# A change to a kernel

A Trainium2 kernel in Tile for eight cores. Each change is traced through the code before it is run; then its result is given, and at the end why.

## The inputs

From the reference program:

~~~python
kernel_name = 'mk_seq_preln_d1_jaxref_r8_e559d8'
~~~

The reference program's inputs, by name, type and shape, before any split over the cores:

~~~text
L0_attn_x: bfloat16 [4, 512, 256]
L0_attn_Wq: bfloat16 [256, 256]
L0_attn_Wk: bfloat16 [64, 256]
L0_attn_Wv: bfloat16 [64, 256]
L0_attn_Wo: bfloat16 [256, 256]
L0_ffn_gate_w: bfloat16 [32, 256]
L0_ffn_w_gate_up: bfloat16 [32, 256, 352]
L0_ffn_w_down: bfloat16 [32, 176, 256]
L0_ffn_ws_gate_up: bfloat16 [256, 704]
L0_ffn_ws_down: bfloat16 [352, 256]
~~~

## The kernel

This version passes the check below. Parts that the changes do not touch are left out, as marked.

~~~python
import numpy as np
from concourse import mybir
import concourse.bass as bass
F32 = mybir.dt.float32
F16 = mybir.dt.float16
BF16 = mybir.dt.bfloat16
ALU = mybir.AluOpType
ACTF = mybir.ActivationFunctionType
AX = mybir.AxisListType
BIG = 100.0
EPS = 1e-5
def input_shard_spec():
    allc = ("core_a", "core_b", "hbm")
    return {
        "L0_attn_x": (("core_a", "core_b"), None, None),
        "L0_ffn_w_gate_up": (allc, None, None),
        "L0_ffn_w_down": (allc, None, None),
    }
def _rope_table():
    inv = 1.0 / 10000.0 ** (np.arange(0, 16, 2, dtype=np.float32) / 16)
    t = np.arange(512, dtype=np.float32)
    f = np.einsum("i,j->ij", t, inv.astype(np.float32)).astype(np.float32)
    c, s = np.cos(f), np.sin(f)
    return np.concatenate([c, c, -s, s], axis=-1).astype(np.float32)
def kernel(tc, ins, outs):
# ... lines 26 to 28 left out
    groups = [list(range(8))]
# ... lines 30 to 35 left out
    c_iota = nc.inline_tensor(np.tile(np.repeat(np.arange(48, dtype=np.float32) - BIG, 4), (128, 1)).astype(np.float16), name="ciota")
# ... lines 37 to 43 left out
    with tc.sbuf_pool(name="sb", bufs=1) as sb, tc.sbuf_pool(name="wk", bufs=2) as wk, \
            tc.psum_pool(name="ps", bufs=1) as ps:
        def pbig():
            return ps.tile([128, 1024], F32, name="pbig", tag="big", bufs=2)
        def psm(dt=F32):
            return ps.tile([128, 512 if dt == F32 else 1024], dt, name="psm" + str(dt)[-3:], tag="sm", bufs=3)
        def ptr(dt=F32):
            return ps.tile([128, 512 if dt == F32 else 1024], dt, name="ptr" + str(dt)[-3:], tag="sm", bufs=3)
        def pacc(dt=F32):
            return ps.tile([128, 512 if dt == F32 else 1024], dt, name="pacc" + str(dt)[-3:], tag="acc", bufs=1)
        idp = sb.tile([128, 256], BF16, name="idp")
        eye2 = sb.tile([128, 2, 288], F16, name="eye2")
        idbf = idp[:, 0:128]
        xa = sb.tile([128, 4, 256], BF16, name="xa")
        wkv = sb.tile([128, 256], BF16, name="wkv")
        wq = sb.tile([128, 2, 256], BF16, name="wq")
        rope = sb.tile([128, 4, 32], F32, name="rope")
        id16 = sb.tile([128, 128], F16, name="id16")
        qpad = sb.tile([128, 2, 8, 2, 64], F16, name="qpad")
        kpad = sb.tile([128, 4, 4, 64], F16, name="kpad")
        vaug = sb.tile([128, 4, 4, 33], F16, name="vaug")
        kt = sb.tile([128, 2, 512], F16, name="kt")
        ones = sb.tile([128, 512], BF16, name="ones")
        warm = sb.tile([128, 4], F32, name="warm")
        mhalf = sb.tile([128, 4], F32, name="mhalf")
        z16 = sb.tile([128, 256], F16, name="z16")
        wt = sb.tile([128, 2, 384], BF16, name="wt")
        xt = sb.tile([128, 2, 512], BF16, name="xt")
        rows = sb.tile([128, 7, 128], F16, name="rows")
        rowt = sb.tile([128, 7, 128], F16, name="rowt")
        ropo = sb.tile([128, 2, 32], F32, name="ropo")
        yv = sb.tile([128, 4, 64], F32, name="yv")
        yq = sb.tile([128, 2, 128], F32, name="yq")
        v32 = sb.tile([128, 4, 64], F32, name="v32")
        qta = sb.tile([128, 8, 256], F16, name="qta")
# ... lines 79 to 84 left out
        wop = sb.tile([128, 2, 2, 128], BF16, name="wop")
        late = []
        def lload(dst, src):
            late.append(nc.sync.dma_start(out=dst, in_=src))
        wo = sb.tile([128, 2, 256], BF16, name="wo")
        lload(wo[:], ins["L0_attn_Wo"][:, :].rearrange("(c p) f -> p c f", p=128))
        gw = sb.tile([32, 256], BF16, name="gw")
        lload(gw[:], ins["L0_ffn_gate_w"][:, :])
        trio = sb.tile([128, 256], F16, name="trio")
        lload(trio[:], c_tri[:, :])
        iota = sb.tile([128, 192], F16, name="iota")
        lload(iota[:], c_iota[:, :])
        iotap = sb.tile([128, 1], F32, name="iotap")
        lload(iotap[:], c_iotap[:, :])
        emt = sb.tile([64, 2048], F16, name="emt")
        lload(emt[:], c_em[:, :])
        wsg = sb.tile([128, 2, 704], BF16, name="wsg")
        lload(wsg[:], ins["L0_ffn_ws_gate_up"][:, :].rearrange("(c p) f -> p c f", p=128))
        wsd = sb.tile([88, 4, 256], BF16, name="wsd")
        lload(wsd[:], ins["L0_ffn_ws_down"][:, :].rearrange("(c p) f -> p c f", p=88))
        wgu = sb.tile([128, 4, 2, 352], BF16, name="wgu")
        lload(wgu[:], ins["L0_ffn_w_gate_up"][:, :, :].rearrange("e (c p) f -> p (e c) f", p=128))
        wdn = sb.tile([88, 4, 2, 256], BF16, name="wdn")
        lload(wdn[:], ins["L0_ffn_w_down"][:, :, :].rearrange("e (c p) f -> p (e c) f", p=88))
        def lntail(st, n, pre):
            mv = sb.tile([128, n, 2], F32, name=pre + "mv")
            rs = sb.tile([128, n], F32, name=pre + "rs")
            nm = sb.tile([128, n], F32, name=pre + "nm")
            ve = sb.tile([128, n], F32, name=pre + "ve")
            for j in range(n):
                nc.vector.bn_aggr(mv[:, j, :], st[:, j, :])
            nc.vector.tensor_scalar(ve[:], mv[:, :, 1], EPS, None, ALU.add)
            nc.gpsimd.tensor_tensor(rs[:], ve[:], mhalf[:, 0:n], ALU.pow)
            nc.vector.tensor_scalar(nm[:], mv[:, :, 0], -1.0, None, ALU.mult)
            return nm, rs
        def lnstats(src, n, pre):
            st = sb.tile([128, n, 6], F32, name=pre + "st")
            for j in range(n):
                nc.vector.bn_stats(st[:, j, :], src[:, j, :])
            return lntail(st, n, pre)
        ET = mybir.EngineType
        with tc.manual_schedule(engines={ET.PE, ET.DVE, ET.Activation, ET.Pool}):
# ... lines 127 to 145 left out
            st1 = sb.tile([128, 4, 6], F32, name="l1st")
# ... lines 147 to 165 left out
            mv = sb.tile([128, 4, 2], F32, name="l1mv")
            rs = sb.tile([128, 4], F32, name="l1rs")
            ve = sb.tile([128, 4], F32, name="l1ve")
# ... lines 169 to 206 left out
            nc.gpsimd.tensor_tensor(rope[:], rope[:], rs[:].unsqueeze(2).to_broadcast([128, 4, 32]), ALU.mult)
            for j in range(2):
                for c in range(2):
                    nc.gpsimd.tensor_copy(wop[:, j, c, :].rearrange("p (i u d) -> p i u d", i=4, u=2),
                                          wo[:, j, c * 128:(c + 1) * 128].rearrange("p (u i d) -> p i u d", u=2, i=4))
            nc.vector.tensor_copy(ropo[:], rope[:, bass.ds(vh_ * 2, 2), :])
            def rope_apply(eng, y, tab, n, nh, pre, mid=None):
                t1 = sb.tile([128, n, nh, 16], F32, name=pre + "t1")
                t2 = sb.tile([128, n, nh, 16], F32, name=pre + "t2")
                bc = lambda ap: ap.unsqueeze(2).to_broadcast([128, n, nh, ap.shape[-1]])
                eng.tensor_tensor(t2[:, :, :, 0:8], y[:, :, :, 8:16], bc(tab[:, :, 16:24]), ALU.mult)
                eng.tensor_tensor(t2[:, :, :, 8:16], y[:, :, :, 0:8], bc(tab[:, :, 24:32]), ALU.mult)
                eng.tensor_tensor(t1[:], y, bc(tab[:, :, 0:16]), ALU.mult)
                if mid is not None:
                    mid()
                eng.tensor_tensor(t1[:], t1[:], t2[:], ALU.add)
                return t1
# ... lines 224 to 239 left out
            nc.scalar.copy(kt[:], pv)
            def qtrans(bb, cp):
                p = pbig()[:].bitcast(F16) if bb >= 2 else psm(F16)
                pv = p[:, 0:512].rearrange("p (b t) -> p b t", b=2)
                for b in range(2):
                    for j in range(2):
                        nc.tensor.transpose(pv[:, b, j * 128:(j + 1) * 128], qpad[:, j, bb * 2 + b, :, :].rearrange("p a b -> p (a b)"), id16[:])
                cp(qta[:, bb * 2:bb * 2 + 2, :], pv)
# ... lines 248 to 257 left out
        for d in late:
            tc.add_manual_dep(d.ins, bns[0].ins.name, mybir.DependencyInfo(mybir.DependencyClass.Sync, mybir.DependencyReason.DATA), reason="load later")
        qtb = sb.tile([128, 8, 256], F16, name="qtb")
        osb = sb.tile([128, 2, 256], F32, name="osb")
        ohl = sb.tile([128, 2, 2, 256], F16, name="ohl")
        ot = sb.tile([128, 2, 2, 256], F16, name="ot")
        def smax(b, n):
            j, u = n // 2, n % 2
            r = slice(u * 64, u * 64 + 64)
            p = psm()
            nc.tensor.matmul(p[:], lhsT=qta[r, b, j * 128:(j + 1) * 128], rhs=kt[r, b // 4, :], start=True, stop=True)
            nc.vector.tensor_reduce(qpad[:, j, b, u, 48:49], p[:], AX.X, ALU.max, negate=True)
        def qtr(b, tp):
            for j in range(2):
                nc.tensor.transpose(tp[:, j * 128:(j + 1) * 128], qpad[:, j, b, :, :].rearrange("p a b -> p (a b)"), id16[:])
            nc.scalar.copy(qtb[:, b, :], tp)
        def stm(b, u):
            r = slice(u * 64, u * 64 + 64)
            p = pbig()
            for k in range(4):
                nc.tensor.matmul(p[:, k * 256:(k + 1) * 256], lhsT=kt[r, b // 4, k * 128:(k + 1) * 128], rhs=qtb[r, b, :], start=True, stop=True)
            return p
        def expo(p):
            pe = wk.tile([128, 4, 256], F16, name="pe", bufs=5)
            nc.scalar.activation(pe[:].rearrange("p k q -> p (k q)"), p[:], ACTF.Exp, scale=0.25)
            return pe
        def pvmm(b, u, pe, acc):
            for j in range(2):
                for k in range(4):
                    nc.tensor.matmul(acc[:, j, b % 2, u, :], lhsT=pe[:, k, j * 128:(j + 1) * 128], rhs=vaug[:, k, 2 * (b // 4) + u, :], start=(k == 0), stop=(k == 3))
        def evac(b0, acc):
            g, i0 = b0 // 4, b0 % 4
            av = acc.rearrange("p j i u d -> p (j i u) d")
            rec = wk.tile([128, 8], F32, name="rec")
            osum = wk.tile([128, 8, 16], F32, name="osum")
            nc.vector.reciprocal(rec[:], av[:, :, 32])
            nc.vector.tensor_reduce(osum[:], av[:, :, 0:32].rearrange("p n (two d) -> p n d two", two=2), AX.X, ALU.add)
            dst = osb[:, :, b0 * 32:b0 * 32 + 64].rearrange("p j (n d) -> p j n d", d=16)
            (nc.gpsimd if b0 < 6 else nc.vector).tensor_tensor(dst, osum[:].rearrange("p (j n) d -> p j n d", j=2),
                                                               rec[:].rearrange("p (j n) -> p j n", j=2).unsqueeze(3).to_broadcast([128, 2, 4, 16]), ALU.mult)
        def otrans(c):
            src = osb[:, :, c * 128:(c + 1) * 128]
            hi = ohl[:, :, 0, c * 128:(c + 1) * 128]
            e1 = nc.gpsimd if c == 0 else nc.vector
            e1.tensor_copy(hi, src)
            e1.tensor_tensor(ohl[:, :, 1, c * 128:(c + 1) * 128], src, hi, ALU.subtract)
            p = ptr(F16)
            pv = p[:, 0:512].rearrange("p (s t) -> p s t", s=2)
            for s_ in range(2):
                for j in range(2):
                    nc.tensor.transpose(pv[:, s_, j * 128:(j + 1) * 128], ohl[:, j, s_, c * 128:(c + 1) * 128], id16[:])
            nc.vector.tensor_copy(ot[:, c, :, :], pv)
        with tc.manual_schedule(engines={ET.PE, ET.DVE, ET.Activation, ET.Pool}):
            smax(0, 0)
            gst = sb.tile([32, 6], F32, name="gst")
            gmv = sb.tile([32, 2], F32, name="gmv")
            gc = sb.tile([32, 256], F32, name="gc")
            ghl = sb.tile([32, 2, 256], F16, name="ghl")
            gcl = sb.tile([128, 2, 32], F16, name="gcl")
            wog = sb.tile([128, 2, 288], F16, name="wog")
            wogl = sb.tile([128, 2, 32], F16, name="wogl")
            nc.vector.bn_stats(gst[:], gw[:])
            nc.vector.bn_aggr(gmv[:], gst[:])
            nc.gpsimd.tensor_tensor(gc[:], gw[:], gmv[:, 0:1].to_broadcast([32, 256]), ALU.subtract)
            nc.gpsimd.tensor_copy(ghl[:, 0, :], gc[:])
            nc.gpsimd.tensor_tensor(ghl[:, 1, :], gc[:], ghl[:, 0, :], ALU.subtract)
            smax(0, 1)
            p = pbig()
            pv = p[:].bitcast(BF16)[:, 0:512].rearrange("p (c n) -> p c n", c=2)
            for c in range(2):
# ... lines 328 to 350 left out
            smax(1, 1)
            st, pe = {}, {}
            for b in range(9):
                if b % 2 == 0 and b < 8:
                    at_ = pacc()
                    tp = at_[:, 264:392].bitcast(F16)
                    acn = at_[:, 0:264].rearrange("p (j i u d) -> p j i u d", j=2, i=2, u=2)
                if b >= 2:
# ... lines 359 to 362 left out
                if b == 7:
                    pe[b - 1, 0] = expo(st[b - 1, 0])
                if b < 8:
                    qtr(b, tp)
                if b >= 1 and b != 7:
                    pe[b - 1, 0] = expo(st[b - 1, 0])
                if b < 7:
                    smax(b + 1, 2)
                if b >= 3 and b % 2 == 1:
                    evac(b - 3, acc)
                if b < 7:
                    smax(b + 1, 3)
                if b < 8:
                    st[b, 1] = stm(b, 1)
                    pe[b, 1] = expo(st[b, 1])
                if b < 6:
                    smax(b + 2, 0)
                if b < 8:
                    st[b, 0] = stm(b, 0)
                if b < 6:
                    smax(b + 2, 1)
                if b == 7:
                    otrans(0)
            pvmm(7, 1, pe[7, 1], acc)
            pvmm(7, 0, pe[7, 0], acc)
            evac(6, acc)
        al = sb.tile([128, 8, 2, 256], F16, name="al")
        al2 = sb.tile([128, 12, 96], F16, name="al2")
        nc.gpsimd.memset(al2[:, 0:4, :], 0.0)
        gm = sb.tile([128, 2, 16], F32, name="gm")
        nc.gpsimd.memset(gm[:], 3.0e38)
        zz = sb.tile([128, 2, 34], F32, name="zz")
        nc.gpsimd.memset(zz[:], 1.0)
        snd = sb.tile([128, 2, 256], F16, name="snd")
        snd2 = sb.tile([128, 96], F16, name="snd2")
        x2 = sb.tile([128, 2, 256], F32, name="x2")
        lg = sb.tile([128, 2, 32], F32, name="lg")
        rs2 = sb.tile([128, 2], F32, name="rs2")
        nmr = sb.tile([128, 2], F32, name="nmr")
        st2 = sb.tile([128, 2, 6], F32, name="st2")
        mv2 = sb.tile([128, 2, 2], F32, name="mv2")
        ve2 = sb.tile([128, 2], F32, name="ve2")
        with tc.manual_schedule(engines={ET.PE, ET.DVE, ET.Activation}):
            px2 = []
            for j in range(2):
# ... lines 408 to 410 left out
                for c in range(2):
                    lx = xt[:, c, bass.ds(ph * 256 + j * 128, 128)]
                    nc.tensor.matmul(o, lhsT=lx, rhs=eye2[:, c, :], start=(c == 0), stop=False)
                    nc.tensor.matmul(p[:, 256:288], lhsT=lx, rhs=gcl[:, c, :], start=False, stop=False)
            otrans(1)
            for j in range(2):
# ... lines 417 to 431 left out
            top = sb.tile([128, 2, 8], F32, name="top")
            gr = sb.tile([128, 2, 16], F32, name="gr")
            keep = sb.tile([128, 2, 8], F32, name="keep")
# ... lines 435 to 439 left out
            msk = sb.tile([128, 2, 32], F32, name="msk")
            nc.vector.tensor_tensor(msk[:].rearrange("p j (g e) -> p (j g) e", g=8), lg[:].rearrange("p j (g e) -> p (j g) e", g=8),
                                    keep[:].rearrange("p j g -> p (j g)").unsqueeze(2).to_broadcast([128, 16, 4]), ALU.mult)
            nmx = sb.tile([128, 2], F32, name="nmx")
# ... lines 444 to 447 left out
            ee = sb.tile([128, 2, 32], F32, name="ee")
            es = sb.tile([128, 2], F32, name="es")
# ... lines 450 to 452 left out
            top2 = sb.tile([128, 2, 8], F32, name="top2")
            er = sb.tile([128, 2, 34], F32, name="er")
# ... lines 455 to 458 left out
            sel = sb.tile([128, 2, 32], F16, name="sel")
            nc.vector.tensor_scalar(sel[:], er[:, :, 0:32], 2.0, None, ALU.is_equal)
            p = pacc()
            nc.tensor.matmul(p[:, 0:64], lhsT=trio[:, 0:128], rhs=sel[:].rearrange("p j e -> p (j e)"), start=True, stop=False)
            nc.tensor.matmul(p[:, 32:64], lhsT=trio[:, 128:256], rhs=sel[:, 0, :], start=False, stop=True)
            nc.tensor.matmul(p[:, 64:96], lhsT=trio[:, 128:256], rhs=sel[:, 0, :], start=True, stop=False)
            nc.tensor.matmul(p[:, 64:96], lhsT=trio[:, 128:256], rhs=sel[:, 1, :], start=False, stop=True)
            nc.vector.scalar_tensor_tensor(snd2[:, 0:64], sel[:].rearrange("p j e -> p (j e)"), -BIG, p[:, 0:64], ALU.mult, ALU.add)
            nc.vector.tensor_copy(snd2[:, 64:96], p[:, 64:96])
        with tc.collective(replica_groups=groups, shared_outs=[al[:], al2[:, 4:12, :]], sems=2) as cc:
            ra, rb = cc.sems
            inc = cc.remote_dma_broadcast_einops(al[:], snd[:], remote_sem=ra, repeat="R p c f -> S p R c f")
            inc2 = cc.remote_dma_broadcast_einops(al2[:, 4:12, :], snd2[:], remote_sem=rb, repeat="R p f -> S p R f")
            cc.wait_inc(ra, inc, acquire=[al[:]])
            cc.wait_inc(rb, inc2, acquire=[al2[:, 4:12, :]])
        at = al[:].rearrange("p r c f -> p (r c) f")
        rec2 = sb.tile([128, 2], F32, name="rec2")
        nc.vector.reciprocal(rec2[:], es[:])
        pw = sb.tile([128, 2, 64], F16, name="pw")
        wtmp = sb.tile([128, 2, 32], F32, name="wtmp")
        for j in range(2):
            nc.vector.tensor_scalar(wtmp[:, j, :], ee[:, j, :], rec2[:, j:j + 1], 16.0, ALU.mult, ALU.mult)
        nc.vector.tensor_tensor(pw[:, :, 32:64], wtmp[:], sel[:], ALU.mult)
        xt16 = sb.tile([128, 2, 256], F16, name="xt16")
        p = ptr(F16)
        pv = p[:, 0:512].rearrange("p (c t) -> p c t", c=2)
        for j in range(2):
            for c in range(2):
                nc.tensor.transpose(pv[:, c, j * 128:(j + 1) * 128], snd[:, j, c * 128:(c + 1) * 128], id16[:])
        nc.scalar.copy(xt16[:], pv)
        sact = sb.tile([88, 4, 256], BF16, name="sact")
        def swiglu(pg, pu, dst, n):
            th = wk.tile([88, 512], F32, name="th")
            a1 = wk.tile([88, 512], F32, name="a1")
            nc.scalar.activation(th[:, 0:n], pg, ACTF.Tanh, scale=0.5)
            nc.vector.scalar_tensor_tensor(a1[:, 0:n], th[:, 0:n], 1.0, pg, ALU.add, ALU.mult)
            nc.vector.scalar_tensor_tensor(dst, a1[:, 0:n], 0.5, pu, ALU.mult, ALU.mult)
        for f2 in range(2):
            p = pbig()
            for half in range(2):
                for f in range(2):
                    col = half * 352 + (f2 * 2 + f) * 88
                    for c in range(2):
                        nc.tensor.matmul(p[0:88, half * 512 + f * 256:half * 512 + (f + 1) * 256], lhsT=wsg[:, c, col:col + 88], rhs=xt16[:, c, :], start=(c == 0), stop=(c == 1))
            swiglu(p[0:88, 0:512], p[0:88, 512:1024], sact[:, f2 * 2:f2 * 2 + 2, :].rearrange("p f t -> p (f t)"), 512)
        def prefix(src, n, pre):
            e1 = sb.tile([128, 14, n], F32, name=pre + "e1")
            e2 = sb.tile([128, 12, n], F32, name=pre + "e2")
            e3 = sb.tile([128, 8, n], F32, name=pre + "e3")
            nc.gpsimd.memset(e1[:, 0:6, :], 0.0)
            nc.gpsimd.memset(e2[:, 0:4, :], 0.0)
            nc.vector.tensor_tensor(e1[:, 6:14, :], src(3, 11), src(2, 10), ALU.add)
            nc.vector.tensor_tensor(e2[:, 4:12, :], e1[:, 6:14, :], e1[:, 4:12, :], ALU.add)
            nc.vector.tensor_tensor(e3[:], e2[:, 4:12, :], e2[:, 0:8, :], ALU.add)
            return e3
        ex = prefix(lambda a_, b_: al2[:, a_:b_, bass.ds(vpid * 4 + 64, 4)], 4, "ex")
        pown = sb.tile([128, 8, 2, 4], F16, name="pown")
        for j in range(2):
            nc.vector.tensor_tensor(pown[:, :, j, :], al2[:, 4:12, bass.ds(vpid * 4 + j * 32, 4)], ex[:], ALU.add)
        dd = sb.tile([128, 16, 192], F16, name="dd")
        po = pown[:].rearrange("p r j e -> p (r j) e")
        for q4 in range(4):
            nc.vector.tensor_tensor(dd[:, q4 * 4:q4 * 4 + 4, :].rearrange("p i (s e) -> p i s e", e=4),
                                    po[:, q4 * 4:q4 * 4 + 4, :].unsqueeze(2).to_broadcast([128, 4, 48, 4]),
                                    iota[:].rearrange("p (s e) -> p s e", e=4).unsqueeze(1).to_broadcast([128, 4, 48, 4]), ALU.is_equal)
        pg0 = psm()
        pg1 = psm()
        for i in range(16):
            for c, pgc in ((0, pg0), (1, pg1)):
                nc.tensor.matmul(pgc[:, 0:192], lhsT=at[:, i, c * 128:(c + 1) * 128], rhs=dd[:, i, :], start=(i == 0), stop=(i == 15))
        xg = sb.tile([128, 2, 192], F16, name="xg")
        nc.vector.tensor_copy(xg[:, 0, :].rearrange("p (e s) -> p s e", e=4), pg0[:, 0:192].rearrange("p (s e) -> p s e", e=4))
        nc.scalar.copy(xg[:, 1, :].rearrange("p (e s) -> p s e", e=4), pg1[:, 0:192].rearrange("p (s e) -> p s e", e=4))
        p = pbig()
        for half in range(2):
            for f in range(2):
                for e in range(4):
                    o = p[0:88, half * 512 + f * 192 + e * 48: half * 512 + f * 192 + e * 48 + 48]
                    col = half * 176 + f * 88
                    for c in range(2):
                        nc.tensor.matmul(o, lhsT=wgu[:, e, c, col:col + 88], rhs=xg[:, c, e * 48:e * 48 + 48], start=(c == 0), stop=(c == 1))
        eact = sb.tile([88, 2, 4, 48], BF16, name="eact")
        swiglu(p[0:88, 0:384], p[0:88, 512:896], eact[:].rearrange("p f e s -> p (f e s)"), 384)
        ysb = sb.tile([128, 2, 256], BF16, name="ysb")
        nc.gpsimd.memset(ysb[:], 0.0)
        p = psm()
        for pr in range(2):
            for sub in range(2):
                for f in range(2):
                    nc.tensor.matmul(p[sub * 64:sub * 64 + 48, pr * 256:(pr + 1) * 256], lhsT=eact[:, f, pr * 2 + sub, :], rhs=wdn[:, pr * 2 + sub, f, :], start=(f == 0), stop=(f == 1))
        nc.vector.tensor_copy(ysb[0:48, :, :].rearrange("p a b -> p (a b)"), p[0:48, :])
        nc.scalar.copy(ysb[64:112, :, :].rearrange("p a b -> p (a b)"), p[64:112, :])
        ya = sb.tile([128, 8, 2, 256], BF16, name="ya")
        with tc.collective(replica_groups=groups, shared_outs=[ya[:]], sems=1) as cc:
            (recv,) = cc.sems
            inc = cc.remote_dma_broadcast_einops(ya[:], ysb[:], remote_sem=recv, repeat="R p c f -> S p R c f")
            cc.wait_inc(recv, inc, acquire=[ya[:]])
        ef = prefix(lambda a_, b_: al2[:, a_:b_, 64:96], 32, "ef")
        nc.vector.tensor_tensor(pw[:, :, 0:32], snd2[:, 0:64].rearrange("p (j e) -> p j e", j=2), ef[:, bass.ds(vpid, 1), :].to_broadcast([128, 2, 32]), ALU.add)
        p = ptr(F16)
        for j in range(2):
            nc.tensor.transpose(p[0:64, j * 128:(j + 1) * 128], pw[:, j, :], id16[:])
        pwt = sb.tile([64, 256], F16, name="pwt")
        nc.vector.tensor_copy(pwt[:], p[0:64, 0:256])
        cm = sb.tile([128, 16, 256], F16, name="cm")
        for q in range(8):
            pb = pbig()
            for a in range(2):
                e = q * 2 + a
                nc.tensor.matmul(pb[:, a * 256:(a + 1) * 256], lhsT=emt[0:32, e * 128:(e + 1) * 128], rhs=pwt[0:32, :], start=True, stop=True)
                nc.tensor.matmul(pb[:, 512 + a * 256:512 + (a + 1) * 256], lhsT=emt[32:64, e * 128:(e + 1) * 128], rhs=pwt[32:64, :], start=True, stop=True)
            wb = wk.tile([128, 512], F16, name="wb")
            nc.scalar.copy(wb[:], pb[:, 512:1024])
            nc.vector.scalar_tensor_tensor(cm[:, q * 2:q * 2 + 2, :].rearrange("p a t -> p (a t)"), pb[:, 0:512], iotap[:, 0:1], wb[:], ALU.is_equal, ALU.mult)
        fin = sb.tile([128, 2, 256], BF16, name="fin")
        fa = sb.tile([128, 2, 8, 256], BF16, name="fa")
        for j in range(2):
            p = pacc() if j == 0 else ptr()
            o = p[:, 0:256]
            for f in range(4):
                nc.tensor.matmul(o, lhsT=sact[:, f, j * 128:(j + 1) * 128], rhs=wsd[:, f, :], start=(f == 0), stop=False)
            for e in range(16):
                nc.tensor.matmul(o, lhsT=cm[:, e, j * 128:(j + 1) * 128], rhs=ya[:, e // 2, e % 2, :], start=False, stop=(e == 15))
            nc.vector.tensor_tensor(fin[:, j, :], o, x2[:, j, :], ALU.add)
        ov = out[:, :, :].rearrange("b (h c p) f -> c p (b h) f", h=2, p=128)
        with tc.collective(replica_groups=groups, shared_outs=[fa[:]], sems=2) as cc:
# ... lines 585 to 587 left out
            for j in range(2):
                cc.wait_inc(cc.sems[j], incs[j], acquire=[fa[:, j, :, :]])
                nc.sync.dma_start(out=ov[j], in_=fa[:, j, :, :])
~~~

## The check

Each version is built for the chip and then run in the instruction-level simulator with its race detector on. The run must end, and the outputs must be finite and agree with the reference within bounds. A version can fail by a data race, a semaphore race, a deadlock, NaN or inf, wrong values, a read of memory that it has not written, or a refusal by the build. The simulator fills memory that was never written with NaN and refuses most reads of bytes that still belong to an earlier tile. Tile gives a tile its slot at its first write; tiles of one tag take their slots in the order in which the code first writes them, while other ready work may be reordered; a deadlock over slots is found when the kernel is built.

## Change 1, to the kernel above

~~~diff
--- before.py
+++ after.py
@@ -204,11 +204,23 @@
                 nc.tensor.matmul(pq[:, j * 256:(j + 1) * 256], lhsT=rowf[:, bass.ds(ph * 256 + j * 128, 128)], rhs=rowf[:, 512:768], start=False, stop=(j == 1))
             pkv = pk[:].rearrange("p (j n) -> p j n", j=4)
             pqv = pq[:].rearrange("p (j n) -> p j n", j=2)
+            gst = sb.tile([32, 6], F32, name="gst")
+            gmv = sb.tile([32, 2], F32, name="gmv")
+            gc = sb.tile([32, 256], F32, name="gc")
+            ghl = sb.tile([32, 2, 256], F16, name="ghl")
+            gcl = sb.tile([128, 2, 32], F16, name="gcl")
+            wog = sb.tile([128, 2, 288], F16, name="wog")
+            wogl = sb.tile([128, 2, 32], F16, name="wogl")
+            nc.vector.bn_stats(gst[:], gw[:])
+            nc.vector.bn_aggr(gmv[:], gst[:])
             nc.gpsimd.tensor_tensor(rope[:], rope[:], rs[:].unsqueeze(2).to_broadcast([128, 4, 32]), ALU.mult)
             for j in range(2):
                 for c in range(2):
                     nc.gpsimd.tensor_copy(wop[:, j, c, :].rearrange("p (i u d) -> p i u d", i=4, u=2),
                                           wo[:, j, c * 128:(c + 1) * 128].rearrange("p (u i d) -> p i u d", u=2, i=4))
+            nc.gpsimd.tensor_tensor(gc[:], gw[:], gmv[:, 0:1].to_broadcast([32, 256]), ALU.subtract)
+            nc.gpsimd.tensor_copy(ghl[:, 0, :], gc[:])
+            nc.gpsimd.tensor_tensor(ghl[:, 1, :], gc[:], ghl[:, 0, :], ALU.subtract)
             nc.vector.tensor_copy(ropo[:], rope[:, bass.ds(vh_ * 2, 2), :])
             def rope_apply(eng, y, tab, n, nh, pre, mid=None):
                 t1 = sb.tile([128, n, nh, 16], F32, name=pre + "t1")
@@ -307,20 +319,24 @@
                 for j in range(2):
                     nc.tensor.transpose(pv[:, s_, j * 128:(j + 1) * 128], ohl[:, j, s_, c * 128:(c + 1) * 128], id16[:])
             nc.vector.tensor_copy(ot[:, c, :, :], pv)
-        with tc.manual_schedule(engines={ET.PE, ET.DVE, ET.Activation, ET.Pool}):
+        al = sb.tile([128, 2, 8, 256], F16, name="al")
+        al2 = sb.tile([128, 12, 96], F16, name="al2")
+        nc.gpsimd.memset(al2[:, 0:4, :], 0.0)
+        gm = sb.tile([128, 2, 16], F32, name="gm")
+        nc.gpsimd.memset(gm[:], 3.0e38)
+        zz = sb.tile([128, 2, 34], F32, name="zz")
+        nc.gpsimd.memset(zz[:], 1.0)
+        snd = sb.tile([128, 2, 256], F16, name="snd")
+        snd2 = sb.tile([128, 96], F16, name="snd2")
+        x2 = sb.tile([128, 2, 256], F32, name="x2")
+        lg = sb.tile([128, 2, 32], F32, name="lg")
+        rs2 = sb.tile([128, 2], F32, name="rs2")
+        nmr = sb.tile([128, 2], F32, name="nmr")
+        st2 = sb.tile([128, 2, 6], F32, name="st2")
+        mv2 = sb.tile([128, 2, 2], F32, name="mv2")
+        ve2 = sb.tile([128, 2], F32, name="ve2")
+        with tc.manual_schedule(engines={ET.PE, ET.DVE, ET.Activation}):
             smax(0, 0)
-            gst = sb.tile([32, 6], F32, name="gst")
-            gmv = sb.tile([32, 2], F32, name="gmv")
-            gc = sb.tile([32, 256], F32, name="gc")
-            ghl = sb.tile([32, 2, 256], F16, name="ghl")
-            gcl = sb.tile([128, 2, 32], F16, name="gcl")
-            wog = sb.tile([128, 2, 288], F16, name="wog")
-            wogl = sb.tile([128, 2, 32], F16, name="wogl")
-            nc.vector.bn_stats(gst[:], gw[:])
-            nc.vector.bn_aggr(gmv[:], gst[:])
-            nc.gpsimd.tensor_tensor(gc[:], gw[:], gmv[:, 0:1].to_broadcast([32, 256]), ALU.subtract)
-            nc.gpsimd.tensor_copy(ghl[:, 0, :], gc[:])
-            nc.gpsimd.tensor_tensor(ghl[:, 1, :], gc[:], ghl[:, 0, :], ALU.subtract)
             smax(0, 1)
             p = pbig()
             pv = p[:].bitcast(BF16)[:, 0:512].rearrange("p (c n) -> p c n", c=2)
@@ -350,68 +366,54 @@
             wpost()
             smax(1, 1)
             st, pe = {}, {}
-            for b in range(9):
-                if b % 2 == 0 and b < 8:
+            for b in range(8):
+                if b % 2 == 0:
                     at_ = pacc()
                     tp = at_[:, 264:392].bitcast(F16)
                     acn = at_[:, 0:264].rearrange("p (j i u d) -> p j i u d", j=2, i=2, u=2)
-                if b >= 2:
+                if b >= 2 and b < 7:
                     if b % 2 == 0:
                         acc = acn
                     pvmm(b - 2, 0, pe[b - 2, 0], acc)
                     pvmm(b - 2, 1, pe[b - 2, 1], acc)
                 if b == 7:
-                    pe[b - 1, 0] = expo(st[b - 1, 0])
-                if b < 8:
-                    qtr(b, tp)
+                    pe[6, 0] = expo(st[6, 0])
+                qtr(b, tp)
                 if b >= 1 and b != 7:
                     pe[b - 1, 0] = expo(st[b - 1, 0])
                 if b < 7:
                     smax(b + 1, 2)
-                if b >= 3 and b % 2 == 1:
+                if b == 3 or b == 5:
                     evac(b - 3, acc)
                 if b < 7:
                     smax(b + 1, 3)
-                if b < 8:
-                    st[b, 1] = stm(b, 1)
-                    pe[b, 1] = expo(st[b, 1])
+                st[b, 1] = stm(b, 1)
+                pe[b, 1] = expo(st[b, 1])
                 if b < 6:
                     smax(b + 2, 0)
-                if b < 8:
-                    st[b, 0] = stm(b, 0)
+                st[b, 0] = stm(b, 0)
                 if b < 6:
                     smax(b + 2, 1)
-                if b == 7:
-                    otrans(0)
+            pe[7, 0] = expo(st[7, 0])
+            otrans(0)
+            pvmm(5, 0, pe[5, 0], acc)
+            pvmm(5, 1, pe[5, 1], acc)
+            evac(4, acc)
+            px2 = []
+            for j in range(2):
+                p = psm()
+                px2.append(p)
+                o = p[:, 0:288]
+                for c in range(2):
+                    lx = xt[:, c, bass.ds(ph * 256 + j * 128, 128)]
+                    nc.tensor.matmul(o, lhsT=lx, rhs=eye2[:, c, :], start=(c == 0), stop=False)
+                    nc.tensor.matmul(p[:, 256:288], lhsT=lx, rhs=gcl[:, c, :], start=False, stop=False)
+            acc = pacc()[:, 0:264].rearrange("p (j i u d) -> p j i u d", j=2, i=2, u=2)
+            pvmm(6, 1, pe[6, 1], acc)
+            pvmm(6, 0, pe[6, 0], acc)
             pvmm(7, 1, pe[7, 1], acc)
             pvmm(7, 0, pe[7, 0], acc)
             evac(6, acc)
-        al = sb.tile([128, 8, 2, 256], F16, name="al")
-        al2 = sb.tile([128, 12, 96], F16, name="al2")
-        nc.gpsimd.memset(al2[:, 0:4, :], 0.0)
-        gm = sb.tile([128, 2, 16], F32, name="gm")
-        nc.gpsimd.memset(gm[:], 3.0e38)
-        zz = sb.tile([128, 2, 34], F32, name="zz")
-        nc.gpsimd.memset(zz[:], 1.0)
-        snd = sb.tile([128, 2, 256], F16, name="snd")
-        snd2 = sb.tile([128, 96], F16, name="snd2")
-        x2 = sb.tile([128, 2, 256], F32, name="x2")
-        lg = sb.tile([128, 2, 32], F32, name="lg")
-        rs2 = sb.tile([128, 2], F32, name="rs2")
-        nmr = sb.tile([128, 2], F32, name="nmr")
-        st2 = sb.tile([128, 2, 6], F32, name="st2")
-        mv2 = sb.tile([128, 2, 2], F32, name="mv2")
-        ve2 = sb.tile([128, 2], F32, name="ve2")
-        with tc.manual_schedule(engines={ET.PE, ET.DVE, ET.Activation}):
-            px2 = []
-            for j in range(2):
-                p = psm()
-                px2.append(p)
-                o = p[:, 0:288]
-                for c in range(2):
-                    lx = xt[:, c, bass.ds(ph * 256 + j * 128, 128)]
-                    nc.tensor.matmul(o, lhsT=lx, rhs=eye2[:, c, :], start=(c == 0), stop=False)
-                    nc.tensor.matmul(p[:, 256:288], lhsT=lx, rhs=gcl[:, c, :], start=False, stop=False)
             otrans(1)
             for j in range(2):
                 p = px2[j]
@@ -458,6 +460,13 @@
                 nc.vector.match_replace(out=er[:, j, :], in_to_replace=top2[:, j, :], in_values=zz[:, j, :], imm_value=2.0)
             sel = sb.tile([128, 2, 32], F16, name="sel")
             nc.vector.tensor_scalar(sel[:], er[:, :, 0:32], 2.0, None, ALU.is_equal)
+            xt16 = sb.tile([128, 2, 256], F16, name="xt16")
+            p = psm(F16)
+            pv = p[:, 0:512].rearrange("p (c t) -> p c t", c=2)
+            for j in range(2):
+                for c in range(2):
+                    nc.tensor.transpose(pv[:, c, j * 128:(j + 1) * 128], snd[:, j, c * 128:(c + 1) * 128], id16[:])
+            nc.scalar.copy(xt16[:], pv)
             p = pacc()
             nc.tensor.matmul(p[:, 0:64], lhsT=trio[:, 0:128], rhs=sel[:].rearrange("p j e -> p (j e)"), start=True, stop=False)
             nc.tensor.matmul(p[:, 32:64], lhsT=trio[:, 128:256], rhs=sel[:, 0, :], start=False, stop=True)
@@ -465,121 +474,127 @@
             nc.tensor.matmul(p[:, 64:96], lhsT=trio[:, 128:256], rhs=sel[:, 1, :], start=False, stop=True)
             nc.vector.scalar_tensor_tensor(snd2[:, 0:64], sel[:].rearrange("p j e -> p (j e)"), -BIG, p[:, 0:64], ALU.mult, ALU.add)
             nc.vector.tensor_copy(snd2[:, 64:96], p[:, 64:96])
-        with tc.collective(replica_groups=groups, shared_outs=[al[:], al2[:, 4:12, :]], sems=2) as cc:
-            ra, rb = cc.sems
-            inc = cc.remote_dma_broadcast_einops(al[:], snd[:], remote_sem=ra, repeat="R p c f -> S p R c f")
-            inc2 = cc.remote_dma_broadcast_einops(al2[:, 4:12, :], snd2[:], remote_sem=rb, repeat="R p f -> S p R f")
-            cc.wait_inc(ra, inc, acquire=[al[:]])
-            cc.wait_inc(rb, inc2, acquire=[al2[:, 4:12, :]])
-        at = al[:].rearrange("p r c f -> p (r c) f")
-        rec2 = sb.tile([128, 2], F32, name="rec2")
-        nc.vector.reciprocal(rec2[:], es[:])
-        pw = sb.tile([128, 2, 64], F16, name="pw")
-        wtmp = sb.tile([128, 2, 32], F32, name="wtmp")
-        for j in range(2):
-            nc.vector.tensor_scalar(wtmp[:, j, :], ee[:, j, :], rec2[:, j:j + 1], 16.0, ALU.mult, ALU.mult)
-        nc.vector.tensor_tensor(pw[:, :, 32:64], wtmp[:], sel[:], ALU.mult)
-        xt16 = sb.tile([128, 2, 256], F16, name="xt16")
-        p = ptr(F16)
-        pv = p[:, 0:512].rearrange("p (c t) -> p c t", c=2)
-        for j in range(2):
-            for c in range(2):
-                nc.tensor.transpose(pv[:, c, j * 128:(j + 1) * 128], snd[:, j, c * 128:(c + 1) * 128], id16[:])
-        nc.scalar.copy(xt16[:], pv)
-        sact = sb.tile([88, 4, 256], BF16, name="sact")
-        def swiglu(pg, pu, dst, n):
-            th = wk.tile([88, 512], F32, name="th")
-            a1 = wk.tile([88, 512], F32, name="a1")
-            nc.scalar.activation(th[:, 0:n], pg, ACTF.Tanh, scale=0.5)
-            nc.vector.scalar_tensor_tensor(a1[:, 0:n], th[:, 0:n], 1.0, pg, ALU.add, ALU.mult)
-            nc.vector.scalar_tensor_tensor(dst, a1[:, 0:n], 0.5, pu, ALU.mult, ALU.mult)
-        for f2 in range(2):
-            p = pbig()
+            with tc.collective(replica_groups=groups, shared_outs=[al[:], al2[:, 4:12, :]], sems=3) as cc:
+                ra, rb, rc = cc.sems
+                i0 = cc.remote_dma_broadcast_einops(al[:, 0, :, :], snd[:, 0, :], remote_sem=ra, repeat="R p f -> S p R f")
+                i1 = cc.remote_dma_broadcast_einops(al2[:, 4:12, :], snd2[:], remote_sem=rb, repeat="R p f -> S p R f")
+                i2 = cc.remote_dma_broadcast_einops(al[:, 1, :, :], snd[:, 1, :], remote_sem=rc, repeat="R p f -> S p R f")
+                cc.wait_inc(rb, i1, acquire=[al2[:, 4:12, :]])
+                cc.wait_inc(ra, i0, acquire=[al[:, 0, :, :]])
+                cc.wait_inc(rc, i2, acquire=[al[:, 1, :, :]])
+            rec2 = sb.tile([128, 2], F32, name="rec2")
+            nc.vector.reciprocal(rec2[:], es[:])
+            pw = sb.tile([128, 2, 64], F16, name="pw")
+            wtmp = sb.tile([128, 2, 32], F32, name="wtmp")
+            for j in range(2):
+                nc.vector.tensor_scalar(wtmp[:, j, :], ee[:, j, :], rec2[:, j:j + 1], 16.0, ALU.mult, ALU.mult)
+            nc.vector.tensor_tensor(pw[:, :, 32:64], wtmp[:], sel[:], ALU.mult)
+            sact = sb.tile([88, 4, 256], BF16, name="sact")
+            def swi1(pg):
+                th = wk.tile([88, 512], F32, name="th")
+                nc.scalar.activation(th[:, 0:pg.shape[-1]], pg, ACTF.Tanh, scale=0.5)
+                return th
+            def swi2(th, pg, pu, dst):
+                n = pg.shape[-1]
+                a1 = wk.tile([88, 512], F32, name="a1")
+                nc.vector.scalar_tensor_tensor(a1[:, 0:n], th[:, 0:n], 1.0, pg, ALU.add, ALU.mult)
+                nc.vector.scalar_tensor_tensor(dst, a1[:, 0:n], 0.5, pu, ALU.mult, ALU.mult)
+            shp, sht = [], []
+            for f2 in range(2):
+                p = pbig()
+                for half in range(2):
+                    for f in range(2):
+                        col = half * 352 + (f2 * 2 + f) * 88
+                        for c in range(2):
+                            nc.tensor.matmul(p[0:88, half * 512 + f * 256:half * 512 + (f + 1) * 256], lhsT=wsg[:, c, col:col + 88], rhs=xt16[:, c, :], start=(c == 0), stop=(c == 1))
+                sht.append(swi1(p[0:88, 0:512]))
+                shp.append(p)
+            def shswi(f2):
+                swi2(sht[f2], shp[f2][0:88, 0:512], shp[f2][0:88, 512:1024], sact[:, f2 * 2:f2 * 2 + 2, :].rearrange("p f t -> p (f t)"))
+            def prefix(eng, src, n, pre):
+                e1 = sb.tile([128, 14, n], F32, name=pre + "e1")
+                e2 = sb.tile([128, 12, n], F32, name=pre + "e2")
+                e3 = sb.tile([128, 8, n], F32, name=pre + "e3")
+                nc.gpsimd.memset(e1[:, 0:6, :], 0.0)
+                nc.gpsimd.memset(e2[:, 0:4, :], 0.0)
+                eng.tensor_tensor(e1[:, 6:14, :], src(3, 11), src(2, 10), ALU.add)
+                eng.tensor_tensor(e2[:, 4:12, :], e1[:, 6:14, :], e1[:, 4:12, :], ALU.add)
+                eng.tensor_tensor(e3[:], e2[:, 4:12, :], e2[:, 0:8, :], ALU.add)
+                return e3
+            ex = prefix(nc.vector, lambda a_, b_: al2[:, a_:b_, bass.ds(vpid * 4 + 64, 4)], 4, "ex")
+            pown = sb.tile([128, 2, 8, 4], F16, name="pown")
+            for j in range(2):
+                nc.vector.tensor_tensor(pown[:, j, :, :], al2[:, 4:12, bass.ds(vpid * 4 + j * 32, 4)], ex[:], ALU.add)
+            dd = sb.tile([128, 16, 192], F16, name="dd")
+            po = pown[:].rearrange("p j r e -> p (j r) e")
+            for eng, lo, hi in ((nc.vector, 0, 4), (nc.gpsimd, 13, 16), (nc.vector, 4, 8), (nc.vector, 8, 13)):
+                n = hi - lo
+                eng.tensor_tensor(dd[:, lo:hi, :].rearrange("p i (s e) -> p i s e", e=4),
+                                  po[:, lo:hi, :].unsqueeze(2).to_broadcast([128, n, 48, 4]),
+                                  iota[:].rearrange("p (s e) -> p s e", e=4).unsqueeze(1).to_broadcast([128, n, 48, 4]), ALU.is_equal)
+            pg0 = psm()
+            pg1 = psm()
+            for i in range(16):
+                for c, pgc in ((0, pg0), (1, pg1)):
+                    nc.tensor.matmul(pgc[:, 0:192], lhsT=al[:, i // 8, i % 8, c * 128:(c + 1) * 128], rhs=dd[:, i, :], start=(i == 0), stop=(i == 15))
+            ef = prefix(nc.gpsimd, lambda a_, b_: al2[:, a_:b_, 64:96], 32, "ef")
+            xg = sb.tile([128, 2, 192], F16, name="xg")
+            nc.vector.tensor_copy(xg[:, 0, :].rearrange("p (e s) -> p s e", e=4), pg0[:, 0:192].rearrange("p (s e) -> p s e", e=4))
+            nc.scalar.copy(xg[:, 1, :].rearrange("p (e s) -> p s e", e=4), pg1[:, 0:192].rearrange("p (s e) -> p s e", e=4))
+            nc.vector.tensor_tensor(pw[:, :, 0:32], snd2[:, 0:64].rearrange("p (j e) -> p j e", j=2), ef[:, bass.ds(vpid, 1), :].to_broadcast([128, 2, 32]), ALU.add)
+            pu2 = [psm(), psm()]
             for half in range(2):
                 for f in range(2):
-                    col = half * 352 + (f2 * 2 + f) * 88
-                    for c in range(2):
-                        nc.tensor.matmul(p[0:88, half * 512 + f * 256:half * 512 + (f + 1) * 256], lhsT=wsg[:, c, col:col + 88], rhs=xt16[:, c, :], start=(c == 0), stop=(c == 1))
-            swiglu(p[0:88, 0:512], p[0:88, 512:1024], sact[:, f2 * 2:f2 * 2 + 2, :].rearrange("p f t -> p (f t)"), 512)
-        def prefix(src, n, pre):
-            e1 = sb.tile([128, 14, n], F32, name=pre + "e1")
-            e2 = sb.tile([128, 12, n], F32, name=pre + "e2")
-            e3 = sb.tile([128, 8, n], F32, name=pre + "e3")
-            nc.gpsimd.memset(e1[:, 0:6, :], 0.0)
-            nc.gpsimd.memset(e2[:, 0:4, :], 0.0)
-            nc.vector.tensor_tensor(e1[:, 6:14, :], src(3, 11), src(2, 10), ALU.add)
-            nc.vector.tensor_tensor(e2[:, 4:12, :], e1[:, 6:14, :], e1[:, 4:12, :], ALU.add)
-            nc.vector.tensor_tensor(e3[:], e2[:, 4:12, :], e2[:, 0:8, :], ALU.add)
-            return e3
-        ex = prefix(lambda a_, b_: al2[:, a_:b_, bass.ds(vpid * 4 + 64, 4)], 4, "ex")
-        pown = sb.tile([128, 8, 2, 4], F16, name="pown")
-        for j in range(2):
-            nc.vector.tensor_tensor(pown[:, :, j, :], al2[:, 4:12, bass.ds(vpid * 4 + j * 32, 4)], ex[:], ALU.add)
-        dd = sb.tile([128, 16, 192], F16, name="dd")
-        po = pown[:].rearrange("p r j e -> p (r j) e")
-        for q4 in range(4):
-            nc.vector.tensor_tensor(dd[:, q4 * 4:q4 * 4 + 4, :].rearrange("p i (s e) -> p i s e", e=4),
-                                    po[:, q4 * 4:q4 * 4 + 4, :].unsqueeze(2).to_broadcast([128, 4, 48, 4]),
-                                    iota[:].rearrange("p (s e) -> p s e", e=4).unsqueeze(1).to_broadcast([128, 4, 48, 4]), ALU.is_equal)
-        pg0 = psm()
-        pg1 = psm()
-        for i in range(16):
-            for c, pgc in ((0, pg0), (1, pg1)):
-                nc.tensor.matmul(pgc[:, 0:192], lhsT=at[:, i, c * 128:(c + 1) * 128], rhs=dd[:, i, :], start=(i == 0), stop=(i == 15))
-        xg = sb.tile([128, 2, 192], F16, name="xg")
-        nc.vector.tensor_copy(xg[:, 0, :].rearrange("p (e s) -> p s e", e=4), pg0[:, 0:192].rearrange("p (s e) -> p s e", e=4))
-        nc.scalar.copy(xg[:, 1, :].rearrange("p (e s) -> p s e", e=4), pg1[:, 0:192].rearrange("p (s e) -> p s e", e=4))
-        p = pbig()
-        for half in range(2):
-            for f in range(2):
-                for e in range(4):
-                    o = p[0:88, half * 512 + f * 192 + e * 48: half * 512 + f * 192 + e * 48 + 48]
-                    col = half * 176 + f * 88
-                    for c in range(2):
-                        nc.tensor.matmul(o, lhsT=wgu[:, e, c, col:col + 88], rhs=xg[:, c, e * 48:e * 48 + 48], start=(c == 0), stop=(c == 1))
-        eact = sb.tile([88, 2, 4, 48], BF16, name="eact")
-        swiglu(p[0:88, 0:384], p[0:88, 512:896], eact[:].rearrange("p f e s -> p (f e s)"), 384)
-        ysb = sb.tile([128, 2, 256], BF16, name="ysb")
-        nc.gpsimd.memset(ysb[:], 0.0)
-        p = psm()
-        for pr in range(2):
-            for sub in range(2):
-                for f in range(2):
-                    nc.tensor.matmul(p[sub * 64:sub * 64 + 48, pr * 256:(pr + 1) * 256], lhsT=eact[:, f, pr * 2 + sub, :], rhs=wdn[:, pr * 2 + sub, f, :], start=(f == 0), stop=(f == 1))
-        nc.vector.tensor_copy(ysb[0:48, :, :].rearrange("p a b -> p (a b)"), p[0:48, :])
-        nc.scalar.copy(ysb[64:112, :, :].rearrange("p a b -> p (a b)"), p[64:112, :])
-        ya = sb.tile([128, 8, 2, 256], BF16, name="ya")
-        with tc.collective(replica_groups=groups, shared_outs=[ya[:]], sems=1) as cc:
-            (recv,) = cc.sems
-            inc = cc.remote_dma_broadcast_einops(ya[:], ysb[:], remote_sem=recv, repeat="R p c f -> S p R c f")
-            cc.wait_inc(recv, inc, acquire=[ya[:]])
-        ef = prefix(lambda a_, b_: al2[:, a_:b_, 64:96], 32, "ef")
-        nc.vector.tensor_tensor(pw[:, :, 0:32], snd2[:, 0:64].rearrange("p (j e) -> p j e", j=2), ef[:, bass.ds(vpid, 1), :].to_broadcast([128, 2, 32]), ALU.add)
-        p = ptr(F16)
-        for j in range(2):
-            nc.tensor.transpose(p[0:64, j * 128:(j + 1) * 128], pw[:, j, :], id16[:])
-        pwt = sb.tile([64, 256], F16, name="pwt")
-        nc.vector.tensor_copy(pwt[:], p[0:64, 0:256])
-        cm = sb.tile([128, 16, 256], F16, name="cm")
-        for q in range(8):
-            pb = pbig()
-            for a in range(2):
-                e = q * 2 + a
-                nc.tensor.matmul(pb[:, a * 256:(a + 1) * 256], lhsT=emt[0:32, e * 128:(e + 1) * 128], rhs=pwt[0:32, :], start=True, stop=True)
-                nc.tensor.matmul(pb[:, 512 + a * 256:512 + (a + 1) * 256], lhsT=emt[32:64, e * 128:(e + 1) * 128], rhs=pwt[32:64, :], start=True, stop=True)
-            wb = wk.tile([128, 512], F16, name="wb")
-            nc.scalar.copy(wb[:], pb[:, 512:1024])
-            nc.vector.scalar_tensor_tensor(cm[:, q * 2:q * 2 + 2, :].rearrange("p a t -> p (a t)"), pb[:, 0:512], iotap[:, 0:1], wb[:], ALU.is_equal, ALU.mult)
-        fin = sb.tile([128, 2, 256], BF16, name="fin")
+                    for e in range(4):
+                        o = pu2[half][0:88, f * 192 + e * 48: f * 192 + e * 48 + 48]
+                        col = half * 176 + f * 88
+                        for c in range(2):
+                            nc.tensor.matmul(o, lhsT=wgu[:, e, c, col:col + 88], rhs=xg[:, c, e * 48:e * 48 + 48], start=(c == 0), stop=(c == 1))
+            eact = sb.tile([88, 2, 4, 48], BF16, name="eact")
+            eth = swi1(pu2[0][0:88, 0:384])
+            shswi(0)
+            swi2(eth, pu2[0][0:88, 0:384], pu2[1][0:88, 0:384], eact[:].rearrange("p f e s -> p (f e s)"))
+            p = pacc(F16)
+            for j in range(2):
+                nc.tensor.transpose(p[0:64, j * 128:(j + 1) * 128], pw[:, j, :], id16[:])
+            pwt = sb.tile([64, 256], F16, name="pwt")
+            nc.scalar.copy(pwt[:], p[0:64, 0:256])
+            ysb = sb.tile([128, 2, 256], BF16, name="ysb")
+            nc.gpsimd.memset(ysb[:], 0.0)
+            p = psm()
+            for pr in range(2):
+                for sub in range(2):
+                    for f in range(2):
+                        nc.tensor.matmul(p[sub * 64:sub * 64 + 48, pr * 256:(pr + 1) * 256], lhsT=eact[:, f, pr * 2 + sub, :], rhs=wdn[:, pr * 2 + sub, f, :], start=(f == 0), stop=(f == 1))
+            nc.vector.tensor_copy(ysb[0:48, :, :].rearrange("p a b -> p (a b)"), p[0:48, :])
+            nc.scalar.copy(ysb[64:112, :, :].rearrange("p a b -> p (a b)"), p[64:112, :])
+            ya = sb.tile([128, 8, 2, 256], BF16, name="ya")
+            with tc.collective(replica_groups=groups, shared_outs=[ya[:]], sems=1) as cc:
+                (recv,) = cc.sems
+                inc = cc.remote_dma_broadcast_einops(ya[:], ysb[:], remote_sem=recv, repeat="R p c f -> S p R c f")
+                cc.wait_inc(recv, inc, acquire=[ya[:]])
+            cm = sb.tile([128, 16, 256], F16, name="cm")
+            shswi(1)
+            pc = [pacc(), psm()]
+            for q in range(8):
+                pb = pbig()
+                for a in range(2):
+                    e = q * 2 + a
+                    nc.tensor.matmul(pb[:, a * 256:(a + 1) * 256], lhsT=emt[0:32, e * 128:(e + 1) * 128], rhs=pwt[0:32, :], start=True, stop=True)
+                    nc.tensor.matmul(pb[:, 512 + a * 256:512 + (a + 1) * 256], lhsT=emt[32:64, e * 128:(e + 1) * 128], rhs=pwt[32:64, :], start=True, stop=True)
+                wb = wk.tile([128, 512], F16, name="wb")
+                nc.scalar.copy(wb[:], pb[:, 512:1024])
+                nc.vector.scalar_tensor_tensor(cm[:, q * 2:q * 2 + 2, :].rearrange("p a t -> p (a t)"), pb[:, 0:512], iotap[:, 0:1], wb[:], ALU.is_equal, ALU.mult)
+            for j in range(2):
+                for f in range(4):
+                    nc.tensor.matmul(pc[j][:, 0:256], lhsT=sact[:, f, j * 128:(j + 1) * 128], rhs=wsd[:, f, :], start=(f == 0), stop=False)
+            fin = sb.tile([128, 2, 256], BF16, name="fin")
+            for j in range(2):
+                o = pc[j][:, 0:256]
+                for e in range(16):
+                    nc.tensor.matmul(o, lhsT=cm[:, e, j * 128:(j + 1) * 128], rhs=ya[:, e // 2, e % 2, :], start=False, stop=(e == 15))
+                nc.vector.tensor_tensor(fin[:, j, :], o, x2[:, j, :], ALU.add)
         fa = sb.tile([128, 2, 8, 256], BF16, name="fa")
-        for j in range(2):
-            p = pacc() if j == 0 else ptr()
-            o = p[:, 0:256]
-            for f in range(4):
-                nc.tensor.matmul(o, lhsT=sact[:, f, j * 128:(j + 1) * 128], rhs=wsd[:, f, :], start=(f == 0), stop=False)
-            for e in range(16):
-                nc.tensor.matmul(o, lhsT=cm[:, e, j * 128:(j + 1) * 128], rhs=ya[:, e // 2, e % 2, :], start=False, stop=(e == 15))
-            nc.vector.tensor_tensor(fin[:, j, :], o, x2[:, j, :], ALU.add)
         ov = out[:, :, :].rearrange("b (h c p) f -> c p (b h) f", h=2, p=128)
         with tc.collective(replica_groups=groups, shared_outs=[fa[:]], sems=2) as cc:
             incs = []
~~~

### Trace

1. Hunks in order.
- Hunk 1 moves the gate statistics (`gst`, `gmv`, `gc`, `ghl`) into the first manual block. DVE and Pool touch them, and they read `gw`.
- Hunk 2 moves `al` (now `[128, 2, 8, 256]`), `al2`, `gm`, `zz` and others ahead of the attention block, and drops Pool from that block's manual engines.
- Hunk 3 changes the `b` loop to 8 trips. `pvmm(5)`, `evac(4)`, the two `px2` tiles (tag sm) and a fresh `pacc()` move behind it; wk tag `pe` has 5 slots.
- Hunk 4 moves `xt16` up, on an sm slot.
- Hunk 5 splits the first collective three ways, re-indexes `pown`/`dd`/`al`, and splits swiglu into `swi1`/`swi2` (tags th and a1, 2 slots each). It also gives Pool part of `dd` and `ef`, and changes the tags of the expert PSUM tiles. Everything up to `fin` is now in manual order.

2. Hunk 1: can `nc.vector.bn_stats(gst[:], gw[:])` wait for a load that waits for DVE? Every late load depends on `bns[0]`. The line that makes `bns` is left out. If it is the layer-1 statistics of `st1`, it precedes on DVE and there is no cycle. The printed Pool copy `wop <- wo` already reads a late load in this block, before the dependency is added. `gc` on Pool needs `gmv`, issued earlier on DVE. `gcl`, `wog` and `wogl` keep their names for the left-out lines that follow. No fault shows.

3. Accumulator tiles, tag acc, one slot. At b=6, `at_ = pacc()` is first written by `pvmm(4,0)`. The b=4 tile's last reader is `evac(2)` at b=5, earlier in code. At b=7 no pvmm runs; `qtr(7, tp)` uses columns 264:392 of the b=6 tile. After the loop `acc` is still the b=6 `acn`: `pvmm(5,0)` and `pvmm(5,1)` fill i=1 next to i=0 from b=4, then `evac(4)` reads 264 columns, all written. The new `pacc()` is first written by `pvmm(6,1)`, after that read. `pvmm(6)` and `pvmm(7)` fill all of j, i, u, and `evac(6)` reads them. Does a start flag break a group? The Trainium skill's PSUM page says `first_mm` clears the whole bank's bits but not its data; each k=0..3 group closes before the next opens, so values stay.

4. Tag `pe`, 5 slots, in first-write order: [0,1]=0, [0,0]=1, [1,1]=2, [1,0]=3, ... [5,1]=10, [5,0]=11, [6,1]=12, [6,0]=13, [7,1]=14, [7,0]=15. Number 5, [2,0], at b=3 needs one freed slot; numbers 0 and 1 are both read at b=2. Number 13 at b=7 can take the slot of 8 or 9, which are [4,1] and [4,0], both read at b=6. Number 14 can take the other of the two. Is this a cycle? ACT stops at that expo. PE goes on: `stm(7,0)` needed only st[6,0]'s slot, freed by the expo at the top of b=7. The `otrans(0)` transposes need `ohl` from Pool and an sm slot. `pvmm(5,*)` needs pe numbers 10 and 11, long written. None of these waits for ACT's expo of [7,0], so PE reaches `pvmm(5,0)` and frees a slot. With order fixed per engine there is no cycle; only a builder that demanded one order over all engines would stick, and nothing printed says that.

5. sm slots here: `otrans(0)`'s tile is freed by the DVE copy to `ot`. The two `px2` tiles take two slots, and `otrans(1)` takes the third. `px2` is consumed in lines left out (417 to 431 and 450 to 452). `xt16`'s `psm(F16)` follows them and `snd`'s writing. `evac(4)` multiplies on Pool and `evac(6)` on DVE; both write `osb` columns 128:256 before `otrans(1)` reads them, and Tile tracks this although Pool is no longer manual.

6. Collective. `al[:, 0, :, :]` is [128, 8, 256] against `snd[:, 0, :]` [128, 256], with repeat `"R p f -> S p R f"`, the form used for `al2`. Three sends have three semaphores, and each is waited on once with its own increment: `rb, i1`, `ra, i0`, `rc, i2`. The acquired regions together cover `al` and `al2[:, 4:12, :]`. Rows 0:4 of `al2` come from the Pool memset. No wait shares a semaphore.

7. Indices: `pown[:, j, r, :]` flattened as `(j r)` gives i = 8j + r. The matmul uses `al[:, i // 8, i % 8, ...]`: i=0 is j 0 r 0, i=9 is j 1 r 1, i=15 is j 1 r 7. `snd[:, j]` sits in `al[:, j]`, so token halves agree. `dd` is written 0:4, 13:16, 4:8, 8:13: all 16 rows. Pool's slice reads only SBUF tiles of one dtype, so its ban on PSUM is not touched. The order over i changes a one-hot sum only.

8. Tag th, 2 slots: `sht[0]`, `sht[1]`, then `eth`. `eth = swi1(...)` needs `sht[0]`'s slot, whose reader is `shswi(0)`, the next code line. ACT waits for DVE's first op of `shswi(0)`. DVE before it has the `xg` copy, then `pw[:, :, 0:32]`, which waits for `ef` on Pool. Pool needs `al2` and `pown`, both available. Nothing there waits for `eth`; `swi2(eth, ...)` is later on DVE. So ACT is released. Tag a1 goes shared 0, expert, shared 1, each read at once.

9. Tag big: `shp[0]` and `shp[1]` occupy both slots. The expert tiles are now `psm()`, so they do not need big. `shswi(0)` frees one, and `shswi(1)` stands before the `q` loop. Had the expert tile stayed big it would have waited for `shswi(0)`. Tag sm: pg0, pg1, pu2[0] fill three slots; pu2[1] needs an `xg` copy, which precedes. The ysb tile needs `swi2(eth)` or pg1's copy, both earlier, and pc[1] follows. Tag acc: trio tile, read by DVE into `snd2`; then the F16 `pacc`, read by the `pwt` copy; then pc[0]. All releases precede in code.

10. Operands: `swi2` takes one PSUM input per instruction (`pg`, then `pu`) with an SBUF partner, as the PSUM page requires. `pu2[half][0:88, f*192 + e*48 ...]` runs to 384, inside 512 columns. `pc[j]` opens at f=0 and closes at e=15 in its own bank, and no other start falls in it. `sact` halves 0:2 and 2:4 are written before those matmuls. `fin` is whole before the last collective.

11. Pool free order: the `ef` and `ex` memsets cover e1 0:6 and e2 0:4, and rows 6:14 and 4:12 come from the adds; e2's add reads e1 4:12. `ysb` is zeroed before its partition copies. Tile orders these.

12. Weighing: the riskiest new accesses are the slots claimed before their old reader in code, `pe[7, 0]` and `eth`. They are closed by `pvmm(5, 0, pe[5, 0], acc)` on PE and `shswi(0)` on DVE, neither of which waits for the ACT instruction that stands waiting for the slot. The rest of the risk is a deadlock from the unseen `bns` line or from a collective inside the manual block. The forecast is a pass.

Verdict before the run: it passes the check (chance of passing: 71 in 100).

### Result

The version was refused by the build.

~~~text
AssertionError: tensor_tensor on nc.gpsimd: is_equal with in0 dt.float16, in1 dt.float16 and out dt.float16 has no Pool-engine datapath: with a floating-point out the Pool engine runs only pow, or add, subtract and mult on floating-point inputs (neuron-cc: NCC_IBIR766 "the Pool engine only supports pow/add/subtract/mult for float TensorTensor", or NCC_IXCG966 / NCC_IXCG083 when in0 is a 32- or 64-bit integer); use nc.vector.tensor_tensor
~~~

## Trying a fix

The message rejects a `tensor_tensor` on `nc.gpsimd` with `is_equal`, in0, in1 and out all float16: with a floating-point out the Pool engine runs only pow, add, subtract and mult. The operands are `po`, a view of the F16 tile `pown`; `iota`, F16; and `dd`, F16. The entry `(nc.gpsimd, 13, 16)` in the loop that the change rewrote sends rows 13 to 15 of `dd` to Pool with `ALU.is_equal`. Before the change every row went to `nc.vector`. Step 7 looked at memory and dtype, not at the operation. A repair can run these three rows on the engine named by the message. The printed Pool `tensor_tensor` calls otherwise use add, subtract, mult or pow, `ef` included, so only this entry needs mending.

~~~diff
--- before.py
+++ after.py
@@ -528,5 +528,5 @@
             dd = sb.tile([128, 16, 192], F16, name="dd")
             po = pown[:].rearrange("p j r e -> p (j r) e")
-            for eng, lo, hi in ((nc.vector, 0, 4), (nc.gpsimd, 13, 16), (nc.vector, 4, 8), (nc.vector, 8, 13)):
+            for eng, lo, hi in ((nc.vector, 0, 4), (nc.vector, 4, 8), (nc.vector, 8, 13), (nc.vector, 13, 16)):
                 n = hi - lo
                 eng.tensor_tensor(dd[:, lo:hi, :].rearrange("p i (s e) -> p i s e", e=4),
~~~

All four `is_equal` calls now run on `nc.vector`, as before the change, and 0:4, 4:8, 8:13 and 13:16 still cover 16 rows. No tile or byte is added. The DVE order gains one instruction that needs only `pown` and `iota`, so it forms no cycle. The refusal came before any schedule was shown, so a slot deadlock around `pe[7, 0]` or `eth`, or trouble with collectives inside the manual block, may still be hidden. The slot counts argue against it. Chance of passing: 72 in 100.

The patched version passed the check.

The run confirms that the build accepts the four compares on DVE and that the outputs pass the check; the patched version was not run on a chip. The deadlock the forecast still allowed for did not appear. The patch cures the fault. It gives up only Pool's share of `dd`, while the `ef` prefix stays on Pool. No other printed line needs mending.

## Why change 1 failed

The deciding rule comes from the message: for `tensor_tensor` Pool has a short list of operations for a floating-point output, and a compare is not on it. Before the change the loop called `nc.vector.tensor_tensor` by name for all four slices, which is what protected it. Choosing the engine through the loop variable `eng` let an operation from outside that list reach Pool.

On a chip. The build refuses this version, so no program exists and nothing reaches a chip.

The trace in hindsight. Step 7 went wrong. It closed the Pool slice with "Pool's slice reads only SBUF tiles of one dtype, so its ban on PSUM is not touched", and never asked whether Pool has the operation. The printed line ends in `ALU.is_equal`, while every Pool `tensor_tensor` printed in the passing kernel uses pow, mult, add or subtract, and every printed compare goes through `nc.vector`. That contrast was visible before the run, and it marked the compare on Pool as a new pairing of engine and operation.

Step 10, headed as the operand check, covered `swi2`, `pu2`, `pc` and `fin` and did not return to `dd`. Step 12 then named slot waits as the riskiest places and left the engine move out, so its forecast of a pass was wrong. The row count in step 7 holds: 4 + 3 + 4 + 5 is 16. The patched version keeps those four ranges and passes.

To carry over. When an elementwise instruction moves from `nc.vector` to `nc.gpsimd`, check its operation together with its input and output dtypes against what Pool supports, besides checking that its operands are in SBUF. For a `tensor_tensor` on `nc.gpsimd` with a floating-point output, a compare such as `is_equal` is refused.
